# Reordering the triangle-packing copies and giving each one its own count on `packed`

A Trainium2 kernel in raw Bass, reviewed for correctness before it was run.

## The reference

~~~python
import numpy as np
import jax
import jax.numpy as jnp
def _softmax(x, axis=-1):
    return jax.nn.softmax(x, axis=axis)
def _gelu(x):
    return jax.nn.gelu(x, approximate=True)
def _silu(x):
    return jax.nn.silu(x)
def _sigmoid(x):
    return jax.nn.sigmoid(x)
def _layernorm(x, axis=-1, eps=1e-05):
    m = jnp.mean(x, axis=axis, keepdims=True)
    v = jnp.var(x, axis=axis, keepdims=True)
    return (x - m) / jnp.sqrt(v + eps)
def _scatter_add(tgt, idx, src, axis=0):
    return tgt.at[idx].add(src)
def _segment_sum(src, seg, n):
    return jax.ops.segment_sum(src, seg, n)
kernel_name = 'mk_rec_standalone_d1_rec_r8_6679c5'
def setup_inputs(seed: int=0):
    np.random.seed(seed)
    _w = jnp.asarray
    def _rec_inputs():
        import jax
        import jax.numpy as jnp
        _rk = jax.random.key(seed)
        r_x = 0.00021031 + 1.00007 * jax.random.normal(jax.random.fold_in(_rk, 1), (2048, 64, 128), jnp.float32)
        return r_x
    r_x = _rec_inputs()
    def _L0_rec_setup():
        import jax, jax.numpy as jnp
        import numpy as np
        NUM_FEATURES = 64
        _IU, _JU = np.triu_indices(NUM_FEATURES, k=1)
        key = jax.random.key(seed)
        x = jax.random.normal(key, (512, NUM_FEATURES, 128), dtype=jnp.float32)
        return {'x': x}
    _L0_rec_all = _L0_rec_setup()
    _L0_rec_in = {k: v for k, v in _L0_rec_all.items() if k in ()}
    del _L0_rec_all
    return {'r_x': r_x}
def reference(r_x):
    import jax
    import jax.numpy as jnp
    def _L0_rec_ref(x):
        import jax, jax.numpy as jnp
        import numpy as np
        NUM_FEATURES = 64
        _IU, _JU = np.triu_indices(NUM_FEATURES, k=1)
        gram = jnp.einsum('bfd,bgd->bfg', x, x)
        return gram[:, _IU, _JU]
    y = _L0_rec_ref(r_x)
    return y
_drawn_inputs = setup_inputs
def setup_inputs(seed=0):
    import zlib
    import numpy as np
    out = dict(_drawn_inputs(seed))
    spreads = {}
    factors = {}
    for name, (base, spread) in spreads.items():
        noise = np.random.default_rng([zlib.crc32(name.encode()), seed]).standard_normal(out[name].shape)
        drawn = base * np.exp(spread * noise) if base else spread * noise
        out[name] = jnp.asarray(drawn.astype(out[name].dtype))
    for name, factor in factors.items():
        out[name] = (out[name] * factor).astype(out[name].dtype)
    return out
~~~

## The kernel before

This version failed with a data race:

~~~text
RaceCondition: Single-core race (core 0)
WRITE(upper) without proper synchronization with prior op WRITE(upper) which is DVE instruction #4, but this WRITE is only synchronized with DVE instructions through #2.
Prior Instruction I-1381 : DVE TensorCopy wait:S[swapped]>=2 out=[dt.float32@upper_set:[[6080, 128], [1520, 2], [1, 126]]] in=[dt.float32@square_set+1:[[8192, 128], [2048, 2], [65, 2], [1, 63]]] 
Current Instruction I-1382 : DVE TensorCopy out=[dt.float32@upper_set+125:[[6080, 128], [1520, 2], [1, 122]]] in=[dt.float32@square_set+131:[[8192, 128], [2048, 2], [65, 2], [1, 61]]] 
~~~

~~~python
def build(nc, x, out):
    import concourse.mybir as mybir
    from contextlib import ExitStack
    fp32 = mybir.dt.float32
    ALU = mybir.AluOpType
    P = 128
    BLK = 32
    B, F, D = x.shape
    NOUT = out.shape[1]
    FPP = 8
    UB = P * FPP // F
    PAIRS = UB // 2
    UNITS = B // UB
    GU = BLK // PAIRS
    GROUPS = UNITS // GU
    SG = 2
    STORES = GROUPS // SG
    SU = SG * GU
    HF = F // 2
    XS, TS, XTS, QS = 8, 2, 4, 2
    BODY = 2 * SU
    TURNS = UNITS // BODY
    GB = BODY // GU
    SB = BODY // SU
    N0 = sum(F - 1 - i for i in range(HF))
    N1 = NOUT - N0
    x_units = x.rearrange("(u b) (g t) d -> u (b g) (t d)", b=UB, t=FPP)
    out_rows = out.rearrange("(g b h) n -> h b g n", b=BLK, h=2)
    with ExitStack() as ctx:
        def sb(name, shape):
            return ctx.enter_context(nc.sbuf_tensor(name, shape, fp32))
        def sem(name):
            return ctx.enter_context(nc.semaphore(name))
        x_sb = sb("x_sb", [P, XS, FPP * D])
        xt_sb = sb("xt_sb", [P, XTS, UB * F])
        square = sb("square", [P, QS, SG, HF * F])
        upper = sb("upper", [P, QS, SG, N0])
        lower = sb("lower", [P, QS, SG, N1])
        ident = sb("ident", [P, P])
        xt_ps = ctx.enter_context(nc.psum_tensor("xt_ps", [P, TS, FPP, P], fp32))
        gram_ps = ctx.enter_context(nc.psum_tensor("gram_ps", [P, BLK, F], fp32))
        ident_zeroed = sem("ident_zeroed")
        ident_ready = sem("ident_ready")
        loaded = [sem(f"loaded{s}") for s in range(XS)]
        transposed = sem("transposed")
        moved = sem("moved")
        grams = sem("grams")
        swapped = sem("swapped")
        packed = sem("packed")
        stored = [sem(f"stored{s}") for s in range(QS)]
        block = ctx.enter_context(nc.Block())
        def turns(eng, body):
            body(0)
            with eng.Fori(1, TURNS) as turn:
                body(turn)
        @block.gpsimd
        def _(pool):
            nc.gpsimd.memset(ident[:, :], 0.0).then_inc(ident_zeroed, 1)
            pool.wait_ge(ident_zeroed, 1)
            nc.gpsimd.affine_select(out=ident[:, :], in_=ident[:, :], compare_op=ALU.not_equal, fill=1.0,
                                    base=0, pattern=[[-1, P]], channel_multiplier=1).then_inc(ident_ready, 1)
        @block.sync
        def _(sp):
            def body(turn):
                for k in range(BODY):
                    if not (isinstance(turn, int) and k < XS):
                        sp.wait_ge(transposed, turn * BODY + k - XS + 1)
                    sp.dma_start(x_sb[:, k % XS, :], x_units[turn * BODY + k]).then_inc(loaded[k % XS], 16)
            turns(sp, body)
        @block.tensor
        def _(pe):
            def transpose_unit(turn, k):
                pe.wait_ge(loaded[k % XS], 16 * (turn * (BODY // XS) + k // XS + 1))
                if not (isinstance(turn, int) and k < TS):
                    pe.wait_ge(moved, turn * BODY + k - TS + 1)
                for t in range(FPP):
                    last = nc.tensor.transpose(xt_ps[:, k % TS, t, :], x_sb[:, k % XS, t * D:(t + 1) * D],
                                               ident[:, :])
                last.then_inc(transposed, 1)
            def gram_unit(turn, k):
                pe.wait_ge(moved, turn * BODY + k + 1)
                if k % GU == 0 and not (isinstance(turn, int) and turn * BODY + k < GU):
                    pe.wait_ge(swapped, turn * GB + k // GU)
                for m in range(PAIRS):
                    pair = k % GU * PAIRS + m
                    for h in range(2):
                        xb = xt_sb[:, k % XTS, (2 * m + h) * F:(2 * m + h + 1) * F]
                        last = nc.tensor.matmul(gram_ps[h * F:(h + 1) * F, pair, :], xb, xb, start=True, stop=True)
                last.then_inc(grams, 1)
            def body(turn):
                for k in range(BODY):
                    transpose_unit(turn, k)
                    if k > 0:
                        gram_unit(turn, k - 1)
                    elif not isinstance(turn, int):
                        gram_unit(turn - 1, BODY - 1)
            pe.wait_ge(ident_ready, 1)
            turns(pe, body)
            gram_unit(TURNS - 1, BODY - 1)
        @block.scalar
        def _(act):
            def move_unit(turn, k):
                act.wait_ge(transposed, turn * BODY + k + 1)
                if not (isinstance(turn, int) and turn * BODY + k < XTS):
                    act.wait_ge(grams, turn * BODY + k - XTS + 1)
                nc.scalar.copy(xt_sb[:, k % XTS, :].rearrange("d (c t) -> d t c", t=FPP),
                               xt_ps[:, k % TS, :, :]).then_inc(moved, 1)
            def store(turn, s):
                act.wait_ge(packed, turn * SB + s + 1)
                for h in range(2):
                    for half, rows, cols in ((0, upper, slice(0, N0)), (1, lower, slice(N0, NOUT))):
                        p0 = h * F + half * HF
                        n = cols.stop - cols.start
                        first = (turn * SB + s) * SG
                        if isinstance(turn, int):
                            dst = out_rows[h, :, first:first + SG, cols]
                        else:
                            dst = out_turns[turn, h, :, s * SG:(s + 1) * SG, cols]
                        act.dma_start(dst, rows[p0:p0 + BLK, s, :, 0:n]).then_inc(stored[s], 16)
            out_turns = out.rearrange("(a g b h) n -> a h b g n", g=GB, b=BLK, h=2)
            def body(turn):
                for k in range(BODY):
                    move_unit(turn, k)
                    if k % SU == SU // 2 and not isinstance(turn, int):
                        store(turn - 1, k // SU)
            turns(act, body)
            for s in range(SB):
                store(TURNS - 1, s)
            for s in range(QS):
                act.wait_ge(stored[s], TURNS * 64)
        @block.vector
        def _(dve):
            def swap_group(turn, g):
                dve.wait_ge(grams, (turn * GB + g + 1) * GU)
                s, a = g // SG % QS, g % SG
                nc.vector.transpose(square[:, s, a, :].rearrange("p (i j) -> p j i", j=F),
                                    gram_ps[:, :, :].rearrange("p b j -> p j b")).then_inc(swapped, 1)
            def pack(turn, s, part, parts):
                if part == 0:
                    dve.wait_ge(swapped, (turn * SB + s + 1) * SG)
                    if not isinstance(turn, int):
                        dve.wait_ge(stored[s], turn * 64)
                pieces = [(rows, j0, i, 2) for rows, j0 in ((upper, 0), (lower, HF)) for i in range(0, HF - 2, 2)]
                pieces += [(upper, 0, HF - 2, 1), (upper, 0, HF - 1, 1), (lower, HF, HF - 2, 1)]
                mine = pieces[part * len(pieces) // parts:(part + 1) * len(pieces) // parts]
                for rows, j0, i, count in mine:
                    n = F - 1 - j0 - i
                    at = sum(F - 1 - j0 - r for r in range(i))
                    start = i * F + j0 + i + 1
                    if count == 1:
                        src = square[:, s, :, start:start + n]
                        dst = rows[:, s, :, at:at + n]
                    else:
                        src = square[:, s, :, start:start + 2 * (F + 1)].rearrange("p a (r j) -> p a r j", r=2)[:, :, :, 0:n]
                        dst = rows[:, s, :, at:at + 2 * n].rearrange("p a (r j) -> p a r j", r=2)
                    last = nc.vector.tensor_copy(dst, src)
                if part == parts - 1:
                    last.then_inc(packed, 1)
            def body(turn):
                for s in range(SB):
                    for a in range(SG):
                        swap_group(turn, s * SG + a)
                        if s > 0:
                            pack(turn, s - 1, a, SG)
                        elif not isinstance(turn, int):
                            pack(turn - 1, SB - 1, a, SG)
            turns(dve, body)
            pack(TURNS - 1, SB - 1, 0, 1)
_IN = "r_x"
def kernel(**inputs):
    import numpy as np
    import concourse.bacc as bacc
    from concourse import mybir
    from concourse.bass_utils import run_bass_kernel_spmd
    a = np.ascontiguousarray(inputs[_IN])
    batches, features, _ = a.shape
    nc = bacc.Bacc("TRN2", target_bir_lowering=False, num_devices=1)
    x = nc.dram_tensor("x", a.shape, mybir.dt.float32, kind="ExternalInput").ap()
    out = nc.dram_tensor("out", (batches, features * (features - 1) // 2), mybir.dt.float32,
                         kind="ExternalOutput").ap()
    build(nc, x, out)
    r = run_bass_kernel_spmd(nc, [{"x": a}], core_ids=[0])
    return r.results[0]["out"]
~~~

## The change

The kernel computes a 64x64 Gram matrix per batch, block-transposes it into `square`, and packs the strict upper triangle into `upper` and `lower` for storing. Two-row copies write one surplus element, which the next copy into the same buffer must overwrite, so consecutive copies into one buffer need an order. The change alternates copies between the two buffers, lets every copy increment `packed`, and makes each copy wait until all but its immediate predecessor have finished. This orders the overlapping writes while two copies stay in flight, and `store` now waits for all 33 copies of its slot.

~~~diff
--- before.py
+++ after.py
@@ -23,8 +23,10 @@
     GB = BODY // GU
     SB = BODY // SU
     N0 = sum(F - 1 - i for i in range(HF))
     N1 = NOUT - N0
+    PIECES = [(half, i, 2) for i in range(0, HF - 2, 2) for half in (0, 1)]
+    PIECES += [(0, HF - 2, 1), (1, HF - 2, 1), (0, HF - 1, 1)]
     x_units = x.rearrange("(u b) (g t) d -> u (b g) (t d)", b=UB, t=FPP)
     out_rows = out.rearrange("(g b h) n -> h b g n", b=BLK, h=2)
     with ExitStack() as ctx:
         def sb(name, shape):
@@ -105,9 +107,9 @@
                     act.wait_ge(grams, turn * BODY + k - XTS + 1)
                 nc.scalar.copy(xt_sb[:, k % XTS, :].rearrange("d (c t) -> d t c", t=FPP),
                                xt_ps[:, k % TS, :, :]).then_inc(moved, 1)
             def store(turn, s):
-                act.wait_ge(packed, turn * SB + s + 1)
+                act.wait_ge(packed, (turn * SB + s + 1) * len(PIECES))
                 for h in range(2):
                     for half, rows, cols in ((0, upper, slice(0, N0)), (1, lower, slice(N0, NOUT))):
                         p0 = h * F + half * HF
                         n = cols.stop - cols.start
@@ -139,12 +141,14 @@
                 if part == 0:
                     dve.wait_ge(swapped, (turn * SB + s + 1) * SG)
                     if not isinstance(turn, int):
                         dve.wait_ge(stored[s], turn * 64)
-                pieces = [(rows, j0, i, 2) for rows, j0 in ((upper, 0), (lower, HF)) for i in range(0, HF - 2, 2)]
-                pieces += [(upper, 0, HF - 2, 1), (upper, 0, HF - 1, 1), (lower, HF, HF - 2, 1)]
-                mine = pieces[part * len(pieces) // parts:(part + 1) * len(pieces) // parts]
-                for rows, j0, i, count in mine:
+                for n_piece in range(part * len(PIECES) // parts, (part + 1) * len(PIECES) // parts):
+                    half, i, count = PIECES[n_piece]
+                    rows, j0 = ((upper, 0), (lower, HF))[half]
+                    done = (turn * SB + s) * len(PIECES) + n_piece - 1
+                    if not (isinstance(turn, int) and done <= 0):
+                        dve.wait_ge(packed, done)
                     n = F - 1 - j0 - i
                     at = sum(F - 1 - j0 - r for r in range(i))
                     start = i * F + j0 + i + 1
                     if count == 1:
@@ -152,11 +156,9 @@
                         dst = rows[:, s, :, at:at + n]
                     else:
                         src = square[:, s, :, start:start + 2 * (F + 1)].rearrange("p a (r j) -> p a r j", r=2)[:, :, :, 0:n]
                         dst = rows[:, s, :, at:at + 2 * n].rearrange("p a (r j) -> p a r j", r=2)
-                    last = nc.vector.tensor_copy(dst, src)
-                if part == parts - 1:
-                    last.then_inc(packed, 1)
+                    nc.vector.tensor_copy(dst, src).then_inc(packed, 1)
             def body(turn):
                 for s in range(SB):
                     for a in range(SG):
                         swap_group(turn, s * SG + a)
~~~

## The check

The check is the build for the chip, then a run in the instruction-level simulator with its race detector on. The run must end, and the outputs must be finite and agree with the reference within bounds. The ways it can end:

A. it passes
B. a data race: two accesses to the same memory (SBUF, PSUM or DRAM) that nothing orders, a PSUM bank conflict among them
C. a semaphore race: a wait that different increments can meet, or an increment or clear that is not ordered with a wait and can change what the wait sees
D. deadlock or hang: instructions wait on each other for ever, whether the build finds the cycle, the simulator stops, or the run times out
E. NaN or inf turns up in an output or on the way
F. wrong values: finite, but they differ from the reference by more than the check allows
G. a read of memory that was never written or still holds another tile's data, or an access out of bounds
H. the build refuses the kernel: no space, an operand or instruction that the hardware rules do not allow, or a check of the builder such as low-precision accumulation
I. the chip stops the program with an error

## The review, before the run

**Constants.** UB=16, PAIRS=8, UNITS=128, GU=4, SU=8, BODY=16, TURNS=8, GB=4, SB=2, N0=1520, N1=496. `PIECES` has 15*2+3 = 33 entries, with strictly alternating halves.

**Overlapping pack writes (the reported race).** Piece (0,0,2) writes upper 0..125 and (0,2,2) starts at 125. Piece n waits for `packed` >= base+n-1, so pieces 0..n-2 are finished. The same-buffer predecessor is always n-2, including the tail: 28 before 30, 29 before 31. Piece n-1 writes the other tensor. Across packs, piece 32 and the next piece 0 both write `upper`, but in different `s` slots. Safe.

**Counts on `packed`.** Parts cover 0..15 and 16..32, or 0..32 in the final call. `store` waits for `(turn * SB + s + 1) * len(PIECES)`. The total is 16*33 = 528. The skip at `done <= 0` touches only pieces 0 and 1 of the very first pack. Matches.

**Indices.** The paired source steps F+1 = 65. Its surplus element is (i+2, 0), inside the written `square`, and the largest slice end is 1983. The quadrant transpose gives square[q*32+b, i, j] = gram_ps[q*32+i, b, j], which agrees with `p0` and `out_rows`. Safe.

**Upstream semaphores.**
- `loaded` has one DMA in flight per slot, because SP waits on `transposed`.
- `xt_ps` slots fill separate bank pairs and are guarded by `moved`.
- `xt_sb` is guarded by `grams`.
- `gram_ps` is guarded both ways by `grams` and `swapped`.
- PSUM use is exactly 16 KiB per partition. SBUF use is about 112 KiB per partition.

**Deadlock.** ACT at k=12 waits for pack(turn-1,1). That needs swap(turn,1), hence gram units through 7 of this turn, which are already moved. The new DVE waits refer only to earlier DVE copies. No cycle.

**Reuse of `square`.** swap(turn,0) overwrites slot 0 directly after pieces 31 and 32 of pack(turn-1,0), which read it. DVE has waited only through piece 30. This is a same-engine write after read on an in-order engine. It is probably accepted, but no semaphore closes it.

**Reuse of `upper`/`lower` against the store DMAs: least trust.** The guard is:

`if not isinstance(turn, int): dve.wait_ge(stored[s], turn * 64)`

It skips the wait for every Python-int turn, on the assumption that an int means turn 0. The last call is `pack(TURNS - 1, SB - 1, 0, 1)`, which is pack(7,1) with an int turn, so it never waits for `stored[1]` >= 448.

Slot 1 was last read by store(6,1). ACT issues that store in turn 7 at k=12 as four DMAs, two from `upper` and two from `lower`. The DVE waits that could order their completion are these:
- pack(6,1), in loop turn 7, waits for `stored[1]` >= 384, which covers only store(5,1).
- pack(7,0) waits for `stored[0]` >= 448, which is the other slot and semaphore.
- swap(7,3) waits for `grams` >= 128. That follows ACT's moves 13 to 15, issued after the DMAs, but issuing a DMA does not complete it. The Trainium skill's page on DMA says only the full completion semaphore shows that a transfer is done.
- The new `packed` waits count DVE copies only.

ACT itself waits on `stored` only at the very end. Piece 0 of the final pack therefore writes `upper[:, 1, :, 0:126]` on all 128 partitions while reads of partitions 0..31 and 64..95 are unordered against it. The earlier report shows that the detector judges by semaphore order, so it should flag this even if the transfer usually finishes in time. Value-based guards elsewhere, such as `turn * BODY + k < XTS`, do not have this flaw.

**Numerics.** All fp32, with K=128 in one matmul per Gram. No concern.

**Build.** The new register expressions have the same form as existing waits. There are about 66 more of them in the DVE loop, a small risk.

Chances: A 10, B 83, C 2, D 1, E 0, F 2, G 0, H 2, I 0.

Forecast: B.

## The result

The version failed with a data race.

~~~text
RaceCondition: Single-core race (core 0)
WRITE(square) without proper synchronization with prior op READ(square) which is DVE instruction #36, but this WRITE is only synchronized with DVE instructions through #35.
Prior Instruction I-1448 : DVE TensorCopy wait:S[packed]>=30 out=[dt.float32@lower_set+495:[[1984, 128], [496, 2]]] in=[dt.float32@square_set+1983:[[8192, 128], [2048, 2]]]  update:S[packed]++1
Current Instruction I-1463 : DVE StreamTranspose wait:S[grams]>=R[DVE_tmp_1460] out=[dt.float32@square_set:[[8192, 128], [1, 64], [64, 32]]] in=[dt.float32@gram_ps_set:[[2048, 128], [1, 64], [64, 32]]]  update:S[swapped]++1
~~~

## The repair

A later version passed the same check. Against the failing version:

~~~diff
--- before.py
+++ after.py
@@ -27,7 +27,7 @@
     PIECES = [(half, i, 2) for i in range(0, HF - 2, 2) for half in (0, 1)]
     PIECES += [(0, HF - 2, 1), (1, HF - 2, 1), (0, HF - 1, 1)]
     x_units = x.rearrange("(u b) (g t) d -> u (b g) (t d)", b=UB, t=FPP)
-    out_rows = out.rearrange("(g b h) n -> h b g n", b=BLK, h=2)
+    out_turns = out.rearrange("(a g b h) n -> a h b g n", g=GB, b=BLK, h=2)
     with ExitStack() as ctx:
         def sb(name, shape):
             return ctx.enter_context(nc.sbuf_tensor(name, shape, fp32))
@@ -51,6 +51,8 @@
         packed = sem("packed")
         stored = [sem(f"stored{s}") for s in range(QS)]
         block = ctx.enter_context(nc.Block())
+        def first(turn):
+            return isinstance(turn, int) and turn == 0
         def turns(eng, body):
             body(0)
             with eng.Fori(1, TURNS) as turn:
@@ -65,7 +67,7 @@
         def _(sp):
             def body(turn):
                 for k in range(BODY):
-                    if not (isinstance(turn, int) and k < XS):
+                    if not (first(turn) and k < XS):
                         sp.wait_ge(transposed, turn * BODY + k - XS + 1)
                     sp.dma_start(x_sb[:, k % XS, :], x_units[turn * BODY + k]).then_inc(loaded[k % XS], 16)
             turns(sp, body)
@@ -73,7 +75,7 @@
         def _(pe):
             def transpose_unit(turn, k):
                 pe.wait_ge(loaded[k % XS], 16 * (turn * (BODY // XS) + k // XS + 1))
-                if not (isinstance(turn, int) and k < TS):
+                if not (first(turn) and k < TS):
                     pe.wait_ge(moved, turn * BODY + k - TS + 1)
                 for t in range(FPP):
                     last = nc.tensor.transpose(xt_ps[:, k % TS, t, :], x_sb[:, k % XS, t * D:(t + 1) * D],
@@ -81,7 +83,7 @@
                 last.then_inc(transposed, 1)
             def gram_unit(turn, k):
                 pe.wait_ge(moved, turn * BODY + k + 1)
-                if k % GU == 0 and not (isinstance(turn, int) and turn * BODY + k < GU):
+                if k % GU == 0 and not (first(turn) and turn * BODY + k < GU):
                     pe.wait_ge(swapped, turn * GB + k // GU)
                 for m in range(PAIRS):
                     pair = k % GU * PAIRS + m
@@ -94,7 +96,7 @@
                     transpose_unit(turn, k)
                     if k > 0:
                         gram_unit(turn, k - 1)
-                    elif not isinstance(turn, int):
+                    elif not first(turn):
                         gram_unit(turn - 1, BODY - 1)
             pe.wait_ge(ident_ready, 1)
             turns(pe, body)
@@ -103,7 +105,7 @@
         def _(act):
             def move_unit(turn, k):
                 act.wait_ge(transposed, turn * BODY + k + 1)
-                if not (isinstance(turn, int) and turn * BODY + k < XTS):
+                if not (first(turn) and turn * BODY + k < XTS):
                     act.wait_ge(grams, turn * BODY + k - XTS + 1)
                 nc.scalar.copy(xt_sb[:, k % XTS, :].rearrange("d (c t) -> d t c", t=FPP),
                                xt_ps[:, k % TS, :, :]).then_inc(moved, 1)
@@ -113,17 +115,12 @@
                     for half, rows, cols in ((0, upper, slice(0, N0)), (1, lower, slice(N0, NOUT))):
                         p0 = h * F + half * HF
                         n = cols.stop - cols.start
-                        first = (turn * SB + s) * SG
-                        if isinstance(turn, int):
-                            dst = out_rows[h, :, first:first + SG, cols]
-                        else:
-                            dst = out_turns[turn, h, :, s * SG:(s + 1) * SG, cols]
+                        dst = out_turns[turn, h, :, s * SG:(s + 1) * SG, cols]
                         act.dma_start(dst, rows[p0:p0 + BLK, s, :, 0:n]).then_inc(stored[s], 16)
-            out_turns = out.rearrange("(a g b h) n -> a h b g n", g=GB, b=BLK, h=2)
             def body(turn):
                 for k in range(BODY):
                     move_unit(turn, k)
-                    if k % SU == SU // 2 and not isinstance(turn, int):
+                    if k % SU == SU // 2 and not first(turn):
                         store(turn - 1, k // SU)
             turns(act, body)
             for s in range(SB):
@@ -135,18 +132,20 @@
             def swap_group(turn, g):
                 dve.wait_ge(grams, (turn * GB + g + 1) * GU)
                 s, a = g // SG % QS, g % SG
+                if a == 0 and not first(turn):
+                    dve.wait_ge(packed, (turn * SB + s - 1) * len(PIECES))
                 nc.vector.transpose(square[:, s, a, :].rearrange("p (i j) -> p j i", j=F),
                                     gram_ps[:, :, :].rearrange("p b j -> p j b")).then_inc(swapped, 1)
             def pack(turn, s, part, parts):
                 if part == 0:
                     dve.wait_ge(swapped, (turn * SB + s + 1) * SG)
-                    if not isinstance(turn, int):
+                    if not first(turn):
                         dve.wait_ge(stored[s], turn * 64)
                 for n_piece in range(part * len(PIECES) // parts, (part + 1) * len(PIECES) // parts):
                     half, i, count = PIECES[n_piece]
                     rows, j0 = ((upper, 0), (lower, HF))[half]
                     done = (turn * SB + s) * len(PIECES) + n_piece - 1
-                    if not (isinstance(turn, int) and done <= 0):
+                    if not (first(turn) and done <= 0):
                         dve.wait_ge(packed, done)
                     n = F - 1 - j0 - i
                     at = sum(F - 1 - j0 - r for r in range(i))
@@ -164,7 +163,7 @@
                         swap_group(turn, s * SG + a)
                         if s > 0:
                             pack(turn, s - 1, a, SG)
-                        elif not isinstance(turn, int):
+                        elif not first(turn):
                             pack(turn - 1, SB - 1, a, SG)
             turns(dve, body)
             pack(TURNS - 1, SB - 1, 0, 1)
~~~

## Which parts matter

Each of these was run through the same check:

- the repair without its part at lines 68 to 76 (from `if not (isinstance(turn, int) and k < XS):`) of the failing version: passed the check
- the repair without its part at lines 84 to 97 (from `if k % GU == 0 and not (isinstance(turn, int) and turn * BODY + k < GU`) of the failing version: passed the check
- the repair without its part at lines 126 to 138 (from `if k % SU == SU // 2 and not isinstance(turn, int):`) of the failing version: failed with a data race, as before
- the repair without its part at lines 143 to 167 (from `if not isinstance(turn, int):`) of the failing version: failed with a data race ("RaceCondition: Single-core race (core 0) / WRITE(upper) without proper synchronization with prior op READ(upper) that updates stored1 to 400, but this WRITE only waited on stored1 >= 384. The prior op is SDMA packets on HWDGE queue of Activation (qActDynamicHW) engines 0,1,2,3,4,5,6,7,8,9,10,11,12,13,14,15 (#52 on engine 0). / Prior Instruction I-1331 : ACT DMACopy out=[dt.float32@out_set:R[Activation_tmp_1329][[4032, 32], [129024, 2], [1, 1520]], R64[Activation_bcreg1_lo:Activation_bcreg1_hi]] in=[dt.float32@upper_set+3040:[[6080, 32], [1520, 2], [1, 15")

## Why

The fault is in `swap_group`. It waits for `grams` and then writes `square[:, s, a, :]`:

`dve.wait_ge(grams, (turn * GB + g + 1) * GU)`

Nothing there waits for the copies in `pack` that still read the same slot of `square`.

The tool's numbers can be counted out. `body(0)` on the Vector engine issues these instructions:
- Swaps 0, 1 and 2 are #1 to #3.
- Pieces 0 to 15 of `pack(0, 0)` are #4 to #19.
- Swap 3 is #20.
- Pieces 16 to 32 are #21 to #37.

Instruction #36 is therefore piece 31, `(1, HF - 2, 1)`. Its start is 30*64+32+31 = 1983, its destination is `lower` element 495, and its wait is `packed` >= 30, all as printed. Instruction #38 is `swap_group(1, 0)`, the first instruction of the first loop trip. That fits the register-held `grams` wait and the output at `square` offset 0. It rewrites all 2048 elements of slot 0, `a` = 0, element 1983 among them.

The last `packed` wait before #38 belongs to piece 32, which waits for 31. That proves pieces 0 to 30 complete, which is #35. Pieces 31 and 32 both read slot 0 and are uncovered, and the detector reports #36 first.

No other path closes the gap. Swap(1,0) needs `grams` >= 20, hence Scalar-engine moves through k=3 of turn 1. `store(0, 0)`, which waits for `packed` >= 33, is issued only after the move at k=4. By the code, slot 1 has the same gap at `swap_group(turn, 2)`, after `pack(turn - 1, 1)`.

The missing order is older than the change. The previous `swap_group` did not wait for `packed` either, but its run stopped earlier, at the write-after-write on `upper`. The change orders each copy behind all but its predecessor, which leaves the last two copies of every pack open.

The repair adds, for `a == 0` after turn 0:

`dve.wait_ge(packed, (turn * SB + s - 1) * len(PIECES))`

For turn 1, s=0 this is 33, all of `pack(0, 0)`. For s=1 it is 66, all of `pack(0, 1)`. The swap with `a` = 1 follows in the same queue, so it is covered too. The wait is on completion increments, so it supplies the missing order and does not merely quiet the check. Leaving out lines 126 to 138 brought the same race back. The other edit in that part, `not first(turn)` around `store`, changes nothing, because an int turn inside `body` is always 0.

The failing version held a second race. `pack(TURNS - 1, SB - 1, 0, 1)` passes a Python int, so `if not isinstance(turn, int):` skipped its wait for `stored[1]`. Without lines 143 to 167 the run failed with a write to `upper` that had waited only for `stored1 >= 384`, against a read that raises it to 400. Those numbers are `pack(6, 1)`'s wait, 6*64, and the first of `store(6, 1)`'s four DMAs, 384+16. With `first(turn)` the final pack waits for 448. The other edits in that part do not change what is emitted: its `done` is far above 0, and `body` sees only turn 0 as an int.

The edits at lines 68 to 76 and at lines 84 to 97 are not needed: by reading they emit the same waits, and the kernel passed without each. The single `out_turns` view and the edited condition in `move_unit` emit the same addresses and waits by reading; leaving them out was not run. Nor was a repair made only of the `packed` wait in `swap_group` and the corrected `stored` guard.

## On a chip

Harm from the reported race is not settled: the Trainium skill's page "VectorE: DVE Perf Modes" says the drain between operations is no data-visibility fence, but its measured failures are reads after writes, and this is a write after a read behind two very short copies. The second race, on `upper`, is the more plausible danger, because the skill's page "DMA: Bandwidth & Descriptors" lets only the full completion count show that a transfer is done. No run on a chip is shown for either.

## The review in hindsight

The letter was right, but the place given least trust was not the one that failed first. The review found the failing spot exactly, down to "DVE has waited only through piece 30", and then let it go: "This is a same-engine write after read on an in-order engine. It is probably accepted, but no semaphore closes it." That acceptance was assumed. The earlier report had already judged two instructions of the same engine by semaphore counts alone, "only synchronized with DVE instructions through #2", so engine order was known not to count for two writes, and nothing shown exempted a write after a read.

Order in time would also have ranked the two suspects. The `square` overwrite comes at the first instruction of turn 1, while the final `pack` comes after the loop.

The chosen suspect, the skipped `stored[1]` wait in `pack(TURNS - 1, SB - 1, 0, 1)`, is a real fault. The run without lines 143 to 167 failed there, with the 384 that the review had worked out.

## What to carry to other kernels

When a race between two instructions of one engine is repaired with a rolling wait that leaves the last few in flight, follow those last instructions to whatever next overwrites their sources as well as their destinations. This race detector did not accept program order on the Vector engine for a write after a write or for a write after a read, so each such reuse needs a wait on a completion count or an explicit drain. A guard that tests only whether a loop index is a Python int also drops its wait in an unrolled epilogue that passes an int; test the value of an int index as well.
